# A change to a kernel

A Trainium2 kernel in raw Bass. Each change is traced through the code before it is run; then its result is given, and at the end why.

## The inputs

The reference program's inputs, by name, type and shape:

~~~text
x: float32 [6250, 256]
src: int32 [100000]
dst: int32 [100000]
edge_attr_64: float32 [100000, 64]
L0_gnn_We: float32 [64, 256]
L0_gnn_be: float32 [256]
L0_gnn_W1: float32 [256, 256]
L0_gnn_b1: float32 [256]
L0_gnn_W2: float32 [256, 256]
L0_gnn_b2: float32 [256]
L0_gnn_gamma: float32 [256]
L0_gnn_beta: float32 [256]
L0_mix_ln1_w: float32 [256]
L0_mix_ln1_b: float32 [256]
L0_mix_Wx: float32 [256, 256]
L0_mix_bx: float32 [256]
L0_mix_Wq: float32 [32, 32]
L0_mix_Wk: float32 [32, 32]
L0_mix_Wv: float32 [32, 32]
L0_mix_Wo: float32 [256, 256]
L0_mix_bo: float32 [256]
L0_mix_ln2_w: float32 [256]
L0_mix_ln2_b: float32 [256]
L0_mix_W1: float32 [1024, 256]
L0_mix_b1: float32 [1024]
L0_mix_W2: float32 [256, 1024]
L0_mix_b2: float32 [256]
L0_ffn_W_gat: float32 [256, 16]
L0_ffn_att_src: float32 [4, 4]
L0_ffn_att_dst: float32 [4, 4]
L0_ffn_b_gat: float32 [16]
L0_ffn_ln_gamma: float32 [16]
L0_ffn_ln_beta: float32 [16]
L0_ffn_W1: float32 [4, 256, 512]
L0_ffn_b1: float32 [4, 512]
L0_ffn_W2: float32 [4, 512, 256]
L0_ffn_b2: float32 [4, 256]
L0_ffn_edge_index: int32 [2, 131072]
~~~

## The kernel

This version passes the check below. Parts that the changes do not touch are left out, as marked.

~~~python
import math
import struct
from collections import namedtuple
from contextlib import ExitStack
import concourse.bass as bass
from concourse import mybir
F32 = mybir.dt.float32
BF16 = mybir.dt.bfloat16
I32 = mybir.dt.int32
ALU = mybir.AluOpType
ACT = mybir.ActivationFunctionType
AX = mybir.AxisListType
P = 128
N = 6250
D = 256
KD = D // P
NT = -(-N // P)
# ... lines 18 to 20 left out
B = 8
# ... lines 22 to 30 left out
HEADS = 4
NE = 4
HC = HEADS * NE
ROWC = HEADS + HC
# ... lines 35 to 43 left out
G = 4
NG = NT // G
# ... lines 46 to 52 left out
    def __init__(self, eng, sem, base=0):
        self.eng, self.sem, self.n = eng, sem, base
    def done(self, ins):
        ins.then_inc(self.sem, 1)
        self.n += 1
    def last(self):
        self.eng.wait_ge(self.sem, self.n)
def semaphores(nc, ctx):
    made = []
    def sem(name):
        made.append(nc.alloc_semaphore(name))
        return made[-1]
# ... lines 65 to 69 left out
def build(nc, A, out):
    with ExitStack() as ctx:
        def dram(name, shape, dt=F32):
            return nc.dram_tensor(name, shape, dt).ap()
        def sb(name, shape, dt=F32):
            return ctx.enter_context(nc.sbuf_tensor(name, shape, dt))
        M = {}
# ... lines 77 to 87 left out
        M["xn"] = sb("xn", [P, NT, D])
# ... lines 89 to 105 left out
        with ExitStack() as first:
            def early(name, shape, dt=F32):
                return first.enter_context(nc.sbuf_tensor(name, shape, dt))
# ... lines 109 to 125 left out
def norm_and_indices(nc, A, M):
    ident, eps, xn = M["ident"], M["eps"], M["xn"]
    with ExitStack() as ctx:
        def sb(name, shape, dt=F32):
            return ctx.enter_context(nc.sbuf_tensor(name, shape, dt))
        sem = semaphores(nc, ctx)
# ... lines 132 to 159 left out
        s_out = sem("s_out")
# ... lines 161 to 318 left out
        fill, free, last, held = [0, 0], [0, 0], 1, None
# ... lines 320 to 420 left out
def conv_and_mixer(nc, A, M):
# ... lines 422 to 430 left out
    with ExitStack() as ctx:
        def sb(name, shape, dt=F32):
            return ctx.enter_context(nc.sbuf_tensor("c_" + name, shape, dt))
        sem = semaphores(nc, ctx)
        ps_e = [ctx.enter_context(nc.psum_tensor(f"ps_e{h}", [W1E, HB * D], F32)) for h in range(2)]
        ps_a = ctx.enter_context(nc.psum_tensor("ps_a", [P, 2, 2 * D], F32))
        ps_x = [ctx.enter_context(nc.psum_tensor(f"ps_x{x}", [P, G * P], F32)) for x in range(2)]
# ... lines 438 to 470 left out
        ri = sb("ri", [P, 2, G], I32)
# ... lines 472 to 502 left out
        vv = carve(2, KD, P + 1)
# ... lines 504 to 507 left out
        s_w = sem("s_w_c")
# ... lines 509 to 534 left out
        s_free = [sem(f"s_free_c{x}") for x in range(2)]
# ... lines 536 to 576 left out
        with nc.Block() as block:
# ... lines 578 to 681 left out
            def _(pe):
# ... lines 683 to 714 left out
                def context(n):
                    pe.wait_ge(s_ke, n + 1)
                    full = P if n < NT - 1 else LAST
                    ps_c = ps_x[1][:, 0:KD * (P + 1)].rearrange("p (c n) -> p c n", c=KD)
# ... lines 719 to 852 left out
            def _(act):
# ... lines 854 to 860 left out
                def unit(u):
# ... lines 862 to 900 left out
                    elif u.kind == "y2T":
# ... lines 902 to 905 left out
                        nc.scalar.activation(y2T[:, u.c, 0:w], ps[:, 0:w], ACT.Identity, bias=l2b[:, u.c:u.c + 1], scale=l2w[:, u.c:u.c + 1]).then_inc(s_free[u.bank], 1)
                    elif u.kind == "m1":
# ... lines 908 to 911 left out
                        nc.scalar.activation(hid[:, u.c, 0:w], ps[:, 0:w], ACT.Gelu, bias=mb1[:, u.c:u.c + 1]).then_inc(s_free[u.bank], 1)
                    elif u.kind == "turn":
                        filled(act, u)
                        k = ends_of_turn(i, u.c)[1]
                        nc.scalar.activation(key[:, k, u.d * H:(u.d + 1) * H], ps[:, :], ACT.Copy).then_inc(s_free[u.bank], 1)
# ... lines 917 to 933 left out
                act.dma_start(M["erow"][E2 * ROWC:, :].rearrange("(k c) o -> k (c o)", c=ROWC), none[0:SLOTS, 0:ROWC]).then_inc(s_clr, 16)
# ... lines 935 to 945 left out
            def _(dve):
# ... lines 947 to 959 left out
                nc.vector.memset(vv[:, :, :, P:P + 1], 1.0).then_inc(s_blocks, 1)
# ... lines 961 to 976 left out
                def compare(k):
                    if k >= 2:
                        dve.wait_ge(s_am, NWIN * (k - 1))
                    nc.vector.tensor_tensor(inwin[:, k % 2, :, :], io[0:W1E, None, 0:WIN].broadcast_to([W1E, B, WIN]),
                                            rel[:, k * B:(k + 1) * B][:, :, None].broadcast_to([W1E, B, WIN]), ALU.is_equal).then_inc(s_win, 1)
# ... lines 982 to 997 left out
                def add_window(k):
                    dve.wait_ge(s_nt, k + 1)
                    sums = ps_a[:, k % 2, D:2 * D].rearrange("p (c n) -> p c n", c=KD)
                    for w in range(NWIN):
# ... lines 1002 to 1007 left out
                        nc.vector.tensor_tensor(here, sums[:, :, w * WIN:(w + 1) * WIN], here, ALU.add).then_inc(s_agg, 1)
# ... lines 1009 to 1067 left out
                def listed(part):
                    u = (ends_of_turn(LP, 1)[1] + LC) % 2
                    if part == 0:
# ... lines 1071 to 1075 left out
                        dve.sem_inc(s_below, 1)
                        return
                    nc.vector.tensor_tensor(key[:, 0, :].bitcast(I32), key[:, u, :].bitcast(I32), low13[:, 0:1].broadcast_to([P, C]), ALU.bitwise_and).then_inc(s_list, 1)
# ... lines 1079 to 1095 left out
                def unit(u):
# ... lines 1097 to 1099 left out
                    if u.kind == "n1":
# ... lines 1101 to 1104 left out
                        nc.vector.tensor_tensor(y[:, 0:T, :], xl[:, b, 0:T, :], M["rs1"][:, i * G:i * G + T, None].broadcast_to([P, T, D]), ALU.mult).then_inc(s_y, 1)
                    elif u.kind == "k":
# ... lines 1107 to 1112 left out
                        nc.vector.tensor_reduce(kt[0:full, u.c, :], ps[0:full, 0:T * P].rearrange("p (t s) -> p s t", t=T), AX.X, ALU.max).then_inc(s_free[u.bank], 1)
                        emptied(dve, u)
                        nc.vector.tensor_tensor(kmax[0:full, u.c, :], kmax[0:full, u.c, :], kt[0:full, u.c, :], ALU.max).then_inc(s_km, 1)
                    elif u.kind == "kv":
# ... lines 1117 to 1122 left out
                        nc.vector.tensor_tensor(ke[:, n % 2, :, :], ps[:, :].rearrange("p (c s) -> p c s", c=KD)[:, :, 0:P], top[:, :, :], ALU.subtract).then_inc(s_free[u.bank], 1)
                    elif u.kind == "ctx":
                        filled(dve, u)
                        ps_c = ps[:, 0:KD * (P + 1)].rearrange("p (c n) -> p c n", c=KD)
# ... lines 1127 to 1130 left out
                        nc.vector.scalar_tensor_tensor(kv[:, 1, :], ps_c[:, 1, 0:P], rden[:, 1:2], blocks[:, :], ALU.mult, ALU.mult).then_inc(s_free[u.bank], 1)
                        emptied(dve, u)
                    elif u.kind == "mixw":
# ... lines 1134 to 1137 left out
                        nc.vector.tensor_tensor(mix[:, :, :], ps[:, :].rearrange("p (k n) -> p k n", k=KD), bo[:, None, :].broadcast_to([P, KD, D]), ALU.add).then_inc(s_free[u.bank], 1)
                    elif u.kind == "q":
# ... lines 1140 to 1144 left out
                        nc.vector.tensor_reduce(qm[:, a:a + n], logits, AX.X, ALU.max).then_inc(s_free[u.bank], 1)
                        dve.wait_ge(s_free[u.bank], u.free - 1)
# ... lines 1147 to 1149 left out
                        nc.vector.tensor_tensor(qh, logits, qm[:, a:a + n, None].broadcast_to([P, n, HD]), ALU.subtract).then_inc(s_free[u.bank], 1)
                    elif u.kind == "sm":
# ... lines 1152 to 1158 left out
                        nc.vector.tensor_tensor(qh, qh, qs[:, 0:n, None].broadcast_to([P, n, HD]), ALU.mult).then_inc(s_q, 1)
                    elif u.kind == "mix":
# ... lines 1161 to 1166 left out
                        nc.vector.tensor_tensor(h[:, b, a:e, :], ps[:, 0:(e - a) * D].rearrange("p (t d) -> p t d", d=D), xl[:, b, a:e, :], ALU.add).then_inc(s_free[u.bank], 1)
# ... lines 1168 to 1180 left out
                    elif u.kind == "m2" and u.d == 1:
# ... lines 1182 to 1184 left out
                        nc.vector.tensor_tensor(h[:, b, a:e, :], ps[:, 0:(e - a) * D].rearrange("p (t d) -> p t d", d=D), h[:, b, a:e, :], ALU.add).then_inc(s_free[u.bank], 1)
# ... lines 1186 to 1225 left out
def gine_rest(nc, A, M):
    with ExitStack() as ctx:
        def sb(name, shape, dt=F32):
            return ctx.enter_context(nc.sbuf_tensor(name, shape, dt))
        sem = semaphores(nc, ctx)
        ps_e = [ctx.enter_context(nc.psum_tensor(f"ps_er{h}", [W1E, HB * D], F32)) for h in range(2)]
        ps_a = ctx.enter_context(nc.psum_tensor("ps_ar", [W1E, HB * D], F32))
        we = sb("we_r", [ED + 1, D])
        before = sb("before", [W1E, W1E])
# ... lines 1235 to 1248 left out
        agg = sb("agg_r", [W1E, 2, B, D])
        s_w = sem("s_w")
# ... lines 1251 to 1268 left out
        with nc.Block() as block:
            @block.sync
            def _(sp):
                sp.dma_start(we[0:ED, :], A["We"]).then_inc(s_w, 16)
                sp.dma_start(we[ED:ED + 1, :], mm(A["be"], 1)).then_inc(s_w, 16)
# ... lines 1274 to 1282 left out
            def _(pool):
# ... lines 1284 to 1288 left out
                def gather(i, q):
                    pool.wait_ge(s_const, 2)
                    pool.wait_ge(s_gi, i * 2 + (q + 1))
                    pool.sem_inc(s_pass, 1)
# ... lines 1293 to 1295 left out
                def scatter(i, q):
                    pool.wait_ge(s_si, i * 2 + (q + 1))
                    for b in range(B):
# ... lines 1299 to 1306 left out
                        pool.sem_inc(s_pass, 1)
                        pool.indirect_dma_start(M["agg"], bass.IndirectOffsetOnAxis(ap=sidx[:, q, b:b + 1], axis=0),
                                                agg[:, q, b, :], None, compute_op=ALU.add).then_inc(s_tab[q], 16)
# ... lines 1310 to 1322 left out
            def _(pe):
                pe.wait_ge(s_w, 32)
# ... lines 1325 to 1342 left out
            def _(act):
                with act.Fori(0, S1 // 2) as i:
                    for q in range(2):
# ... lines 1346 to 1349 left out
                        for h in range(2):
# ... lines 1351 to 1353 left out
                            nc.scalar.activation(agg[:, q, h * HB:(h + 1) * HB, :].rearrange("p b d -> p (b d)"), ps_a[:, :], ACT.Copy).then_inc(s_agg, 1)
            @block.vector
            def _(dve):
# ... lines 1357 to 1365 left out
                with dve.Fori(0, S1 // 2) as i:
                    for q in range(2):
# ... lines 1368 to 1375 left out
                        nc.vector.tensor_tensor(same[:, q, :, :], row[:, q, :, :],
                                                dcol[:, :, None].broadcast_to([W1E, B, W1E]), ALU.is_equal).then_inc(s_same[q], 1)
                        dve.wait_ge(s_same[q], i + 1)
                        nc.vector.tensor_tensor(earlier[:, :, :], same[:, q, :, :],
                                                before[:, None, :].broadcast_to([W1E, B, W1E]), ALU.mult).then_inc(s_dve, 1)
                        nc.vector.tensor_scalar(dif[:, :], dcol, -1.0, sparef[:, 0:1], ALU.mult, ALU.add).then_inc(s_dve, 1)
                        dve.wait_ge(s_dve, j + 2)
                        nc.vector.tensor_reduce(cnt[:, :], earlier[:, :, :], AX.X, ALU.max).then_inc(s_dve, 1)
# ... lines 1384 to 1405 left out
def clear_table(nc, M):
    with ExitStack() as ctx:
        sem = semaphores(nc, ctx)
# ... lines 1409 to 1411 left out
        with nc.Block() as block:
# ... lines 1413 to 1425 left out
            def _(sp):
                sp.wait_ge(s_fill, 1)
                sp.dma_start(M["agg"].rearrange("(p r) d -> p r d", p=P), zero[:, None, :].broadcast_to([P, AGR // P, D])).then_inc(s_filled, 16)
                sp.wait_ge(s_filled, 16)
def add_table(nc, M):
    with ExitStack() as ctx:
        sem = semaphores(nc, ctx)
        ag = ctx.enter_context(nc.sbuf_tensor("ag", [P, 2, D], F32))
        ps = [ctx.enter_context(nc.psum_tensor(f"ps_ag{b}", [P, KD, P], F32)) for b in range(2)]
# ... lines 1435 to 1437 left out
        with nc.Block() as block:
            @block.sync
            def _(sp):
                for n in range(NT):
                    if n >= 2:
                        sp.wait_ge(s_turn, n - 1)
                    sp.dma_start(ag[:, n % 2, :], M["agg"][n * P:(n + 1) * P, :]).then_inc(s_ag[n % 2], 16)
# ... lines 1445 to 1467 left out
        self.nc, self.dve, self.key, self.sem = nc, dve, key, sem
        self.k = Chain(dve, sem)
        self.done = [0, 0]
# ... lines 1471 to 1484 left out
        self.done = [self.k.n, self.k.n]
# ... lines 1486 to 1492 left out
    def level(self, level, first, last, flip=None):
# ... lines 1494 to 1510 left out
        self.done = [self.k.n, self.k.n]
class Steps:
    def __init__(self, eng, sem, turn, per, base=0):
        self.eng, self.sem, self.turn, self.per, self.base, self.n = eng, sem, turn, per, base, 0
    def done(self, ins):
        ins.then_inc(self.sem, 1)
        self.n += 1
    def last(self):
        self.eng.wait_ge(self.sem, self.base + self.turn * self.per + self.n)
# ... lines 1520 to 1522 left out
def rsqrt(nc, c, r, v, t, ri, sem):
    c.done(nc.vector.tensor_scalar(r, v, EPS, None, ALU.add))
    c.last()
    c.done(nc.vector.tensor_scalar(v, r, -0.5, None, ALU.mult))
    c.done(nc.vector.tensor_single_scalar(ri, r.bitcast(I32), 1, ALU.logical_shift_right))
    c.last()
    c.done(nc.vector.tensor_scalar(r.bitcast(I32), ri, -1.0, float(0x5F3759DF), ALU.mult, ALU.add))
    for step in range(3):
        c.last()
        c.done(nc.vector.tensor_tensor(t, r, r, ALU.mult))
        c.last()
        c.done(nc.vector.tensor_tensor(t, t, v, ALU.mult))
        c.last()
        m = nc.vector.scalar_tensor_tensor(r, t, 1.5, r, ALU.add, ALU.mult)
        if step < 2:
            c.done(m)
    m.then_inc(sem, 1)
# ... lines 1540 to 1544 left out
        T, nT = G if i < NG else 1, G if n < NG else 1
        body(i // 2, i % 2, T, *[(lambda f=f: f(n // 2, n % 2, nT)) if n <= NG else (lambda: None) for f in ahead])
def nodes(nc, A, M):
    xn, ident = M["xn"], M["ident"]
    W = G * P
    groups = range(NG + 1)
    with ExitStack() as ctx:
        def sb(name, shape, dt=F32):
            return ctx.enter_context(nc.sbuf_tensor("g_" + name, shape, dt))
        sem = semaphores(nc, ctx)
        gw1, gw2, mb2, wgat, att, gb1, gb2, gg, gb = (M[n] for n in ("gw1", "gw2", "mb2", "wgat", "att", "gb1", "gb2", "gg", "gb"))
# ... lines 1556 to 1605 left out
        with nc.Block() as block:
# ... lines 1607 to 1622 left out
            def _(pool):
                nc.gpsimd.tensor_tensor(gb[:, :], gb[:, :], mb2[:, :], ALU.add).then_inc(s_add, 1)
                pool.wait_ge(s_add, 1)
                def rest_of(i):
# ... lines 1627 to 1631 left out
                    pool.sem_inc(s_pass, 1)
# ... lines 1633 to 1635 left out
                    nc.gpsimd.tensor_tensor(om[:, b, 0:T, :], om[:, b, 0:T, :], gb[:, None, :].broadcast_to([P, T, D]), ALU.add).then_inc(s_add, 1)
                def weigh(i):
                    b, T = i % 2, tiles(i)
                    pool.wait_ge(s_hn, i + 1)
                    nc.gpsimd.tensor_tensor(hn[:, b, 0:T, :], hn[:, b, 0:T, :], gg[:, None, :].broadcast_to([P, T, D]), ALU.mult).then_inc(s_gn, 1)
# ... lines 1641 to 1749 left out
            def _(dve):
# ... lines 1751 to 1787 left out
                def summed(i):
# ... lines 1789 to 1791 left out
                    nc.vector.tensor_tensor(xn[:, span(i), :], hn[:, b, 0:T, :], om[:, b, 0:T, :], ALU.add).then_inc(s_x, 1)
                    dve.wait_ge(s_x, i + 1)
                    dve.sem_inc(s_sum, 1)
# ... lines 1795 to 1797 left out
                def rows(i):
# ... lines 1799 to 1805 left out
                    nc.vector.tensor_tensor(ha[:, b, 0:T, 1, :], ph, att[:, 1, None, :].broadcast_to([P, T, HC]), ALU.mult).then_inc(s_hr, 1)
                    dve.wait_ge(s_hr, i + 1)
                    d.last()
                    for a, dst in ((0, M["rows"][:, span(i), 0:HEADS]), (1, M["adst"][:, span(i), :])):
                        nc.vector.tensor_reduce(dst, ha[:, b, 0:T, a, :].rearrange("p t (m e) -> p t m e", e=NE), AX.X, ALU.add).then_inc(s_hd, 1)
# ... lines 1811 to 1824 left out
def gat_edges_and_experts(nc, A, M):
# ... lines 1826 to 1833 left out
    with ExitStack() as ctx:
        def sb(name, shape, dt=F32):
            return ctx.enter_context(nc.sbuf_tensor(name, shape, dt))
        sem = semaphores(nc, ctx)
# ... lines 1838 to 1845 left out
        eo = sb("eo4", [P, 2, G, D])
# ... lines 1847 to 1875 left out
        s_w = [sem(f"s_w4{e}") for e in range(NE)]
        s_b1 = sem("s_b14")
        s_m = sem("s_m4")
        s_ge = sem("s_ge4")
# ... lines 1880 to 1885 left out
        with nc.Block() as block:
            @block.gpsimd
            def _(pool):
# ... lines 1889 to 1893 left out
                def gather(j, r):
                    pool.wait_ge(s_idx[r], j * 16 + 16)
                    pool.sem_inc(s_go, 1)
                    pool.wait_ge(s_put[r], j * 16)
                    pool.sem_inc(s_go, 1)
# ... lines 1899 to 1902 left out
                with pool.Fori(0, last) as j:
                    pool.wait_ge(s_pace, j + 1)
                    pool.sem_inc(s_go, 1)
# ... lines 1906 to 1912 left out
            def _(sp):
# ... lines 1914 to 1923 left out
                for e in range(NE):
                    sp.dma_start(w1[:, e, :, :], A["eW1"][e].rearrange("(k p) n -> p k n", p=P)).then_inc(s_w[e], 16)
                    sp.dma_start(w2[:, e, :, :], A["eW2"][e].rearrange("(k p) n -> p k n", p=P)).then_inc(s_w[e], 16)
                    sp.dma_start(b2[:, e, :], A["eb2"][e].partition_broadcast(P)).then_inc(s_w[e], 16)
# ... lines 1928 to 1934 left out
                for r in range(R):
                    sp.wait_ge(s_put[r], 16 * (last + 1))
                    sp.sem_inc(s_end, 1)
            @block.tensor
            def _(pe):
                def up(u, e, at, w):
                    for c in range(KE):
                        n = u * KE + c
                        if n >= KE - 1:
                            pe.wait_ge(s_ge, n - (KE - 1) + 1)
# ... lines 1945 to 1954 left out
                def down(u, e, b, T):
                    pe.wait_ge(s_ge, u * KE + KE)
# ... lines 1957 to 1964 left out
                pe.sem_inc(s_n, 2)
                pe.wait_ge(s_w[0], 48)
                up(0, 0, at(0), W)
                for e in range(NE):
# ... lines 1969 to 1978 left out
                    if e + 1 < NE:
                        pe.wait_ge(s_w[e + 1], 48)
# ... lines 1981 to 1996 left out
            def _(act):
                def rise(u, e, b, w):
                    act.wait_ge(s_n, u + 1)
                    for c in range(KE):
                        act.wait_ge(s_m, u * KE + (c + 1))
                        nc.scalar.activation(hid[:, b, c, 0:w], ps_m[(u * KE + c) % (KE - 1)][:, 0:w], ACT.Gelu,
                                             bias=b1[:, e * KE + c:e * KE + c + 1]).then_inc(s_ge, 1)
                def store(u, e, b, i, T):
                    act.wait_ge(s_e, u + 3)
                    act.dma_start(M["eo_dram"][:, bass.ds(i * G, T), e, :], eo[:, b, 0:T, :]).then_inc(s_st[b], 16)
                act.sem_inc(s_st[0], 16)
                act.sem_inc(s_st[1], 16)
# ... lines 2009 to 2030 left out
            def _(dve):
# ... lines 2032 to 2047 left out
                def spread(u):
# ... lines 2049 to 2052 left out
                    nc.vector.tensor_tensor(hot_hi[:, b, 0:n, :], cols[:, None, 0:NHI].broadcast_to([P, n, NHI]),
                                            hi[:, at][:, :, None].broadcast_to([P, n, NHI]), ALU.is_equal).then_inc(s_hi, 1)
                    dve.wait_ge(s_hi, u + 1)
                    nc.vector.tensor_tensor(hot_lo[:, b, 0:n, :], cols[:, None, :].broadcast_to([P, n, P]),
                                            lo[:, at][:, :, None].broadcast_to([P, n, P]), ALU.is_equal).then_inc(s_hot, 1)
# ... lines 2058 to 2064 left out
                def offsets():
# ... lines 2066 to 2075 left out
                    z.done(nc.vector.tensor_reduce(M["most"][:, 0:1], M["deg"][:, 0:NT], AX.X, ALU.max))
                    z.last()
                    dve.sem_inc(s_most, 1)
                def give(u, e, b, m, T):
                    dve.wait_ge(s_n, u + 3)
                    dve.wait_ge(s_st[b], m * 16 + 16)
                    nc.vector.tensor_tensor(eo[:, b, 0:T, :], ps_n[b][:, 0:T, :], b2[:, e, None, :].broadcast_to([P, T, D]), ALU.add).then_inc(s_e, 1)
                    dve.sem_inc(s_pace, 1)
                dve.sem_inc(s_e, 2)
                dve.sem_inc(s_pace, AHEAD)
                lists()
                spread(0)
                for e in range(NE):
                    n = e * NG
                    dve.wait_ge(s_w[e], 48)
# ... lines 2091 to 2093 left out
                            give(j * 2 + (n + b), e, b, j + n // 2, G)
                for e in range(NE):
                    u = NE * NG + e
                    add_degrees(u, e % 2)
                    give(u, e, e % 2, u // 2, 1)
                dve.sem_inc(s_pace, E2 // (R * P * MB))
                offsets()
                dve.wait_ge(s_most, 2)
                z.done(nc.vector.tensor_scalar(M["mosti"][:, :], M["most"][:, 1:2], 1.0, None, ALU.max))
# ... lines 2103 to 2109 stand in the diff
        sem = semaphores(nc, ctx)
        el = sb("el", [P, 2, G, K * ROWC])
        start = sb("start5", [P, NT])
        end = sb("end5", [P, NT])
        starti = sb("starti5", [P, NT], I32)
        left = sb("left5", [P, NT])
        slot = sb("slot5", [P, K], I32)
        slotf = sb("slotf5", [P, K])
        mask = sb("mask5", [P, NT, K])
        shift = sb("shift5", [P, NT, K, HEADS])
        e = sb("e5", [P, G, K + 1, HEADS])
        mn = sb("mn", [P, G, HEADS])
        pr = sb("pr5", [P, 2, G, K + 1, ROWC])
        m = sb("m5", [P, NT, HEADS])
        sums = sb("sums5", [P, NT, ROWC])
        den = sb("den5", [P, NT, HEADS])
        bgat, fg, fb = (sb(n + "_r5", [P, HC]) for n in ("bgat", "fg", "fb"))
        fbm = sb("fbm5", [P, NE])
        v = sb("v5", [P, NT])
        r = sb("r5", [P, NT])
        t1 = sb("t15", [P, NT])
        ri = sb("ri5", [P, NT], I32)
        sc = sb("sc5", [P, NT, NE])
# ... lines 2133 to 2139 stand in the diff
        a1 = spare[:, NT * HC:2 * NT * HC].rearrange("p (t c) -> p t c", c=HC)
        wins = spare[:, 2 * NT * HC:3 * NT * HC].rearrange("p (t a b) -> p t a b", a=NE, b=NE)
# ... lines 2142 to 2147 stand in the diff
        s_round = sem("s_round5")
        s_el = [sem(f"s_el{b}") for b in range(2)]
        s_eo = [sem(f"s_eo{b}") for b in range(EB)]
        s_d = sem("s_d5")
        s_dl = sem("s_dl5")
        s_dc = sem("s_dc5")
        s_sub = sem("s_sub5")
        s_exp = sem("s_exp5")
        s_sum = sem("s_sum5")
        s_read = [sem(f"s_read5{b}") for b in range(2)]
        s_gs = sem("s_gs5")
        s_ge = sem("s_ge5")
        s_gd = sem("s_gd5")
# ... lines 2161 to 2175 stand in the diff
            most = nc.values_load(M["mosti"][0:1, 0:1], engines=[eng.engine], min_val=0, max_val=E2,
                                  skip_runtime_bounds_check_because="it is a number of in-edges, of which there are E2")
            return (most + (SLOTS - 1)) // SLOTS
        with nc.Block() as block:
            @block.sync
# ... lines 2181 to 2194 stand in the diff
                    for i, T in groups():
# ... lines 2196 to 2213 stand in the diff
                with pool.Fori(0, rounds(pool)) as turn:
                    pool.wait_ge(s_round, turn + 1)
                    pool.sem_inc(s_go, 1)
                    for i, T in groups():
                        b = i % 2
                        pool.wait_ge(s_read[b], turn * USES[b] + (i // 2 + 1))
                        pool.sem_inc(s_go, 1)
                        for t in range(T):
                            pool.indirect_dma_start(el[:, b, t, :], None, M["erow"],
                                                    bass.IndirectOffsetOnAxis(ap=starti[:, i * G + t:i * G + t + 1], axis=0)).then_inc(s_el[b], 16)
                for i, T in groups():
                    pool.wait_ge(s_out[i % EB], i // EB + 1)
                    rows, p = (T * P, P) if T == G else (LAST, LAST)
                    pool.dma_start(out[i * (G * P):i * (G * P) + rows, :].rearrange("(t p) d -> p t d", p=p), accs(i)[0:p, 0:T, :]).then_inc(s_st[i % 4], 16)
                for b in range(4):
                    pool.wait_ge(s_st[b], 16 * ((NG + 4 - b) // 4))
            @block.tensor
            def _(pe):
                for i, T in groups():
                    pe.wait_ge(s_eo[i % EB], landed(i))
                    if i >= 2:
# ... lines 2235 to 2242 stand in the diff
            @block.vector
            def _(dve):
                c = Chain(dve, s_d)
                a = M["rows"][:, :, 0:HEADS]
                c.done(nc.vector.tensor_copy(start[:, :], M["off"][:, 0:NT]))
                c.done(nc.vector.tensor_copy(left[:, :], M["deg"][:, 0:NT]))
                for b in range(2):
                    dve.sem_inc(s_read[b], 1)
                dve.sem_inc(s_sum, 1)
                c.last()
                def begin(turn):
                    nc.vector.tensor_scalar(starti[:, :], start[:, :], float(ROWC), None, ALU.mult).then_inc(s_round, 1)
                def shifts(s):
                    s.done(nc.vector.tensor_tensor(mask[:, :, :], slotf[:, None, :].broadcast_to([P, NT, K]), left[:, :, None].broadcast_to([P, NT, K]), ALU.is_ge))
# ... lines 2257 to 2259 left out
                    s.done(nc.vector.tensor_tensor(shift[:, :, :, :], mask[:, :, :, None].broadcast_to([P, NT, K, HEADS]),
                                                   M["adst"][:, :, None, :].broadcast_to([P, NT, K, HEADS]), ALU.add))
                def scores(i, T, s, turn):
                    b = i % 2
                    here = slice(i * G, i * G + T)
                    row = el[:, b, 0:T, :].rearrange("p t (k c) -> p t k c", c=ROWC)
# ... lines 2266 to 2268 left out
                    s.done(nc.vector.tensor_tensor(le, row[:, :, :, 0:HEADS], shift[:, here, :, :], ALU.add))
# ... lines 2270 to 2272 left out
                    s.done(nc.vector.tensor_reduce(mn[:, 0:T, :], le.rearrange("p t k h -> p t h k"), AX.X, ALU.max))
# ... lines 2274 to 2276 left out
                    s.done(nc.vector.tensor_tensor(e[:, 0:T, K, :], m[:, here, :], mn[:, 0:T, :], ALU.subtract))
                    s.done(nc.vector.tensor_tensor(le, le, mn[:, 0:T, None, :].broadcast_to([P, T, K, HEADS]), ALU.subtract))
                    s.last()
                    nc.vector.tensor_copy(m[:, here, :], mn[:, 0:T, :]).then_inc(s_sub, 1)
                def weigh(i, T, s, turn):
# ... lines 2282 to 2292 left out
                    s.done(nc.vector.tensor_tensor(pr[:, b, 0:T, K, 0:HC].rearrange("p t (h c) -> p t h c", c=NE),
                                                   sums[:, here, 0:HC].rearrange("p t (h c) -> p t h c", c=NE),
                                                   scale[:, :, :, None].broadcast_to([P, T, HEADS, NE]), ALU.mult))
                    s.last()
                    s.done(nc.vector.tensor_tensor(scale, scale, sums[:, here, HC:ROWC], ALU.mult))
                def add_up(i, T, s, turn):
# ... lines 2299 to 2307 left out
                    nc.vector.tensor_tensor(sums[:, here, :], pr[:, b, 0:T, 0, :], pr[:, b, 0:T, K, :], ALU.add).then_inc(s_sum, 1)
                begin(0)
                c.done(nc.vector.tensor_tensor(den[:, :, :], a, M["adst"][:, :, :], ALU.add))
# ... lines 2311 to 2313 left out
                c.done(nc.vector.tensor_copy(sums[:, :, 0:HC], M["rows"][:, :, HEADS:ROWC]))
                c.done(nc.vector.memset(sums[:, :, HC:ROWC], 1.0))
                c.last()
                c.done(nc.vector.scalar_tensor_tensor(m[:, :, :], den[:, :, :], 0.2, den[:, :, :], ALU.mult, ALU.max))
                for x in range(NE):
                    if x:
                        c.done(nc.vector.memset(low[:, x, 0:x], 1.0))
                    c.done(nc.vector.memset(low[:, x, x:], 0.0))
                dve.sem_inc(s_exp, 1)
                c.last()
                with dve.Fori(0, rounds(dve)) as turn:
# ... lines 2325 to 2328 left out
                    s.done(nc.vector.tensor_scalar(left[:, :], left[:, :], -float(K), None, ALU.add))
                    s.last()
                    for i, T in groups():
                        scores(i, T, s, turn)
                        if i:
                            add_up(i - 1, G, s, turn)
                        weigh(i, T, s, turn)
                    add_up(NG, 1, s, turn)
# ... lines 2337 to 2412 stand in the diff
                combine(NG, 1)
def layout(inputs):
    import numpy as np
    t = lambda a: np.ascontiguousarray(np.asarray(a))
    col = lambda a: np.ascontiguousarray(np.asarray(a).reshape(-1, P).T)
    tail = lambda a, v: np.pad(np.asarray(a), (0, E1P - E1), constant_values=v)
    g, m, f = "L0_gnn_", "L0_mix_", "L0_ffn_"
    return {
        "x": t(inputs["x"]), "src": tail(inputs["src"], 0), "dst": tail(inputs["dst"], 1 << 20),
        "eaT": t(np.pad(np.asarray(inputs["edge_attr_64"]).T, ((0, 0), (0, E1P - E1)))),
        "We": t(inputs[g + "We"]), "be": t(inputs[g + "be"]), "gW1": t(inputs[g + "W1"]), "gb1": col(inputs[g + "b1"]),
        "gW2": t(inputs[g + "W2"]), "gb2": t(inputs[g + "b2"]), "gg": t(inputs[g + "gamma"]), "gb": t(inputs[g + "beta"]),
        "l1w": col(inputs[m + "ln1_w"]), "l1b": col(inputs[m + "ln1_b"]), "l2w": col(inputs[m + "ln2_w"]), "l2b": col(inputs[m + "ln2_b"]),
        "WxT": t(np.asarray(inputs[m + "Wx"]).T), "bx": col(inputs[m + "bx"]), "WqT": t(np.asarray(inputs[m + "Wq"]).T),
        "WkT": t(np.asarray(inputs[m + "Wk"]).T), "WvT": t(np.asarray(inputs[m + "Wv"]).T),
        "WoT": t(np.asarray(inputs[m + "Wo"]).T), "bo": t(inputs[m + "bo"]),
        "mW1T": t(np.asarray(inputs[m + "W1"]).T), "mb1": col(inputs[m + "b1"]), "mW2T": t(np.asarray(inputs[m + "W2"]).T), "mb2": t(inputs[m + "b2"]),
        "Wgat": t(inputs[f + "W_gat"]), "asrc": t(inputs[f + "att_src"]), "adst": t(inputs[f + "att_dst"]), "bgat": t(inputs[f + "b_gat"]),
        "fg": t(inputs[f + "ln_gamma"]), "fb": t(inputs[f + "ln_beta"]), "eW1": t(inputs[f + "W1"]), "eb1": col(inputs[f + "b1"]),
# ... lines 2432 to 2444 left out
~~~

## The check

Each version is built for the chip and then run in the instruction-level simulator with its race detector on. The run must end, and the outputs must be finite and agree with the reference within bounds. A version can fail by a data race, a semaphore race, a deadlock, NaN or inf, wrong values, a read of memory that it has not written, or a refusal by the build. The simulator fills memory that was never written with NaN and refuses most reads of bytes that still belong to an earlier tile.

## Change 1, to the kernel above

~~~diff
--- before.py
+++ after.py
@@ -2103,7 +2103,8 @@
                 z.last()
 def attend_and_combine(nc, A, M, out):
     K = SLOTS
-    EB = 4
+    EB = 5
+    HALF = NG // 2
     with ExitStack() as ctx:
         def sb(name, shape, dt=F32):
             return ctx.enter_context(nc.sbuf_tensor(name, shape, dt))
@@ -2133,7 +2134,7 @@
         low = sb("low5", [P, NE, NE])
         sel = sb("sel5", [P, NT, NE])
         g = sb("g5", [P, NT, NE])
-        eo = sb("eo5", [P, EB, G, NE, D])
+        eo4 = sb("eo5", [P, EB - 1, G, NE, D])
         ps_c = [ctx.enter_context(nc.psum_tensor(f"ps_c5{b}", [P, G, D], F32)) for b in range(2)]
         spare = shift[:, :, :, :].rearrange("p t k h -> p (t k h)")
         agg = spare[:, 0:NT * HC].rearrange("p (t c) -> p t c", c=HC)
@@ -2142,6 +2143,7 @@
         ties = spare[:, 3 * NT * HC:4 * NT * HC].rearrange("p (t a b) -> p t a b", a=NE, b=NE)
         assert HC == NE * NE and 4 * HC + 2 <= K * HEADS
         dgm = spare[:, 4 * NT * HC:4 * NT * HC + G * (NE - 1) * P].rearrange("p (t x n) -> p t x n", t=G, n=P)
+        eo_el = el[:, :, :, :].rearrange("p b t c -> p (b t c)")[:, 0:G * NE * D].rearrange("p (t x d) -> p t x d", t=G, d=D)
         acc = pr[:, :, :, :, :].rearrange("p b t k c -> p (b t k c)")[:, 0:4 * G * D].rearrange("p (b t d) -> p b t d", b=4, d=D)
         s_w = sem("s_w5")
         s_slot = sem("s_slot5")
@@ -2161,15 +2163,21 @@
         s_out = [sem(f"s_out5{b}") for b in range(EB)]
         s_st = [sem(f"s_st5{b}") for b in range(4)]
         s_go = sem("s_go5")
+        s_free = sem("s_free5")
         s_dg = sem("s_dg5")
         s_dr2 = sem("s_dr25")
         s_pc = sem("s_pc5")
         def accs(i):
             return acc[:, i % 4, :, :]
+        def eos(i):
+            return eo4[:, i % EB, :, :, :] if i % EB < EB - 1 else eo_el
         USES = [NG // 2 + 1, NG // 2]
         READS = [16 * (NG // 2 * G + 1), 16 * (NG // 2 * G)]
         def landed(i):
-            return 16 * (NE + i // EB)
+            return 16 * ((NE if i % EB < EB - 1 else 1) + i // EB)
+        parts = [(0, HALF * G), (HALF * G, NT)]
+        AFTER = 2
+        SPLIT = [1, 2, 2, 2]
         def groups():
             return [(i, G if i < NG else 1) for i in range(NG + 1)]
         def rounds(eng):
@@ -2181,14 +2189,16 @@
             def _(sp):
                 for t, name in ((bgat, "bgat"), (fg, "fg"), (fb, "fb")):
                     sp.dma_start(t[:, :], A[name].partition_broadcast(P)).then_inc(s_w, 16)
-                for i in range(EB):
+                for i in range(EB - 1):
                     for x in range(NE):
-                        n = 1 + (i * NE + x) * (NG - 2) // (EB * NE)
+                        n = 1 + (i * NE + x) * (NG - 2) // ((EB - 1) * NE)
                         sp.wait_ge(s_read[n % 2], n // 2 + 2)
-                        sp.dma_start(eo[:, i, :, x, :], M["eo_dram"][:, i * G:i * G + G, x, :]).then_inc(s_eo[i], 16)
-                for i, T in groups()[EB:]:
-                    sp.wait_ge(s_out[i % EB], i // EB)
-                    sp.dma_start(eo[:, i % EB, 0:T, :, :], M["eo_dram"][:, i * G:i * G + T, :, :]).then_inc(s_eo[i % EB], 16)
+                        sp.dma_start(eo4[:, i, :, x, :], M["eo_dram"][:, i * G:i * G + G, x, :]).then_inc(s_eo[i], 16)
+                sp.wait_ge(s_free, 1)
+                for i, T in groups()[EB - 1:]:
+                    if i >= EB:
+                        sp.wait_ge(s_out[i % EB], i // EB)
+                    sp.dma_start(eos(i)[:, 0:T, :, :], M["eo_dram"][:, i * G:i * G + T, :, :]).then_inc(s_eo[i % EB], 16)
             @block.scalar
             def _(act):
                 with act.Fori(0, rounds(act)) as turn:
@@ -2196,18 +2206,19 @@
                         act.wait_ge(s_sub, turn * (NG + 1) + (i + 1))
                         act.wait_ge(s_sum, turn * (NG + 1) + max(i, 1))
                         nc.scalar.activation(pr[:, i % 2, 0:T, :, HC:ROWC], e[:, 0:T, :, :], ACT.Exp).then_inc(s_exp, 1)
-                act.wait_ge(s_gs, 1)
-                nc.scalar.activation(g[:, :, :], g[:, :, :], ACT.Exp).then_inc(s_ge, 1)
+                for h, (a, b) in enumerate(parts):
+                    act.wait_ge(s_gs, h + 1)
+                    nc.scalar.activation(g[:, a:b, :], g[:, a:b, :], ACT.Exp).then_inc(s_ge, 1)
                 def spread(i, T):
                     for t in range(T):
                         n = i * G + t
                         if n >= G:
                             act.wait_ge(s_dr2, n - G + 1)
-                        for x in range(1, NE):
+                        for x in range(SPLIT[t], NE):
                             y = nc.scalar.activation(dgm[:, t, x - 1, :], M["ident"][:, :], ACT.Copy, scale=g[:, n, x:x + 1])
                         y.then_inc(s_dg, 1)
-                act.wait_ge(s_gd, 1)
                 for i, T in groups():
+                    act.wait_ge(s_gd, 1 if i < HALF else 2)
                     spread(i, T)
             @block.gpsimd
             def _(pool):
@@ -2235,8 +2246,8 @@
                         pe.wait_ge(s_out[(i - 2) % EB], (i - 2) // EB + 1)
                     for t in range(T):
                         pe.wait_ge(s_dg, i * G + t + 1)
-                        for x in range(1, NE):
-                            y = pe.matmul(ps_c[i % 2][:, t, :], dgm[:, t, x - 1, :], eo[:, i % EB, t, x, :], start=(x == 1), stop=(x == NE - 1))
+                        for x in range(SPLIT[t], NE):
+                            y = pe.matmul(ps_c[i % 2][:, t, :], dgm[:, t, x - 1, :], eos(i)[:, t, x, :], start=(x == SPLIT[t]), stop=(x == NE - 1))
                         y.then_inc(s_dr2, 1)
                     pe.wait_ge(s_dr2, i * G + T)
                     pe.sem_inc(s_pc, 1)
@@ -2337,76 +2348,91 @@
                     dve.wait_ge(s_sum, turn * (NG + 1) + (NG + 2))
                     begin(turn + 1)
                     s.end(True)
-                c.done(nc.vector.tensor_scalar(den[:, :, :], sums[:, :, HC:ROWC], 1e-16, None, ALU.add))
+                dve.sem_inc(s_free, 1)
+                dve.wait_ge(s_w, 48)
+                c.done(nc.vector.tensor_reduce(fbm[:, :], fb[:, :].rearrange("p (h c) -> p c h", c=NE), AX.X, ALU.add))
                 c.last()
-                c.done(nc.vector.reciprocal(den[:, :, :], den[:, :, :]))
-                c.last()
-                c.done(nc.vector.tensor_tensor(agg[:, :, :].rearrange("p t (h c) -> p t h c", c=NE), sums[:, :, 0:HC].rearrange("p t (h c) -> p t h c", c=NE),
-                                               den[:, :, :, None].broadcast_to([P, NT, HEADS, NE]), ALU.mult))
-                dve.wait_ge(s_w, 48)
-                c.last()
+                c.done(nc.vector.tensor_scalar(fbm[:, :], fbm[:, :], 1.0 / HEADS, None, ALU.mult))
                 def rowwise(x, y, op):
-                    c.done(nc.vector.tensor_tensor(x[:, :, :], x[:, :, :], y, op))
-                    c.last()
-                c.done(nc.vector.tensor_reduce(fbm[:, :], fb[:, :].rearrange("p (h c) -> p c h", c=NE), AX.X, ALU.add))
-                rowwise(agg, bgat[:, None, :].broadcast_to([P, NT, HC]), ALU.add)
-                c.done(nc.vector.tensor_reduce(v[:, :], agg[:, :, :], AX.X, ALU.add))
-                c.last()
-                c.done(nc.vector.tensor_scalar(v[:, :], v[:, :], 1.0 / HC, None, ALU.mult))
-                c.last()
-                rowwise(agg, v[:, :, None].broadcast_to([P, NT, HC]), ALU.subtract)
-                c.done(nc.vector.tensor_tensor(a1[:, :, :], agg[:, :, :], agg[:, :, :], ALU.mult))
-                c.last()
-                c.done(nc.vector.tensor_reduce(v[:, :], a1[:, :, :], AX.X, ALU.add))
-                c.last()
-                c.done(nc.vector.tensor_scalar(v[:, :], v[:, :], 1.0 / HC, None, ALU.mult))
-                c.last()
-                rsqrt(nc, c, r[:, :], v[:, :], t1[:, :], ri[:, :], s_d)
-                c.n += 1
-                c.last()
-                c.done(nc.vector.tensor_scalar(r[:, :], r[:, :], 1.0 / HEADS, None, ALU.mult))
-                rowwise(agg, fg[:, None, :].broadcast_to([P, NT, HC]), ALU.mult)
-                c.done(nc.vector.tensor_scalar(fbm[:, :], fbm[:, :], 1.0 / HEADS, None, ALU.mult))
-                c.done(nc.vector.tensor_reduce(sc[:, :, :], agg[:, :, :].rearrange("p t (h c) -> p t c h", c=NE), AX.X, ALU.add))
-                c.last()
-                rowwise(sc, r[:, :, None].broadcast_to([P, NT, NE]), ALU.mult)
-                rowwise(sc, fbm[:, None, :].broadcast_to([P, NT, NE]), ALU.add)
-                col = sc[:, :, None, :].broadcast_to([P, NT, NE, NE])
-                rowe = sc[:, :, :, None].broadcast_to([P, NT, NE, NE])
-                c.done(nc.vector.tensor_tensor(wins[:, :, :, :], col, rowe, ALU.is_gt))
-                c.done(nc.vector.tensor_tensor(ties[:, :, :, :], col, rowe, ALU.is_equal))
-                c.done(nc.vector.tensor_reduce(v[:, :], sc[:, :, :], AX.X, ALU.max))
-                c.last()
-                c.done(nc.vector.tensor_tensor(ties[:, :, :, :], ties[:, :, :, :], low[:, None, :, :].broadcast_to([P, NT, NE, NE]), ALU.mult))
-                nc.vector.tensor_tensor(g[:, :, :], sc[:, :, :], v[:, :, None].broadcast_to([P, NT, NE]), ALU.subtract).then_inc(s_gs, 1)
-                c.last()
-                c.done(nc.vector.tensor_tensor(wins[:, :, :, :], wins[:, :, :, :], ties[:, :, :, :], ALU.add))
-                c.last()
-                c.done(nc.vector.tensor_reduce(sel[:, :, :], wins[:, :, :, :], AX.X, ALU.add))
-                c.last()
-                c.done(nc.vector.tensor_scalar(sel[:, :, :], sel[:, :, :], 1.5, None, ALU.is_lt))
-                c.last()
-                dve.wait_ge(s_ge, 1)
-                rowwise(g, sel[:, :, :], ALU.mult)
-                c.done(nc.vector.tensor_reduce(v[:, :], g[:, :, :], AX.X, ALU.add))
-                c.last()
-                c.done(nc.vector.reciprocal(r[:, :], v[:, :]))
-                c.last()
-                rowwise(g, r[:, :, None].broadcast_to([P, NT, NE]), ALU.mult)
-                dve.sem_inc(s_gd, 1)
+                    c.done(nc.vector.tensor_tensor(x, x, y, op))
+                    c.last()
+                def scored(h):
+                    o, p = parts[h]
+                    n = p - o
+                    dn, ag, sq, vv, rr, ss = den[:, o:p, :], agg[:, o:p, :], a1[:, o:p, :], v[:, o:p], r[:, o:p], sc[:, o:p, :]
+                    wn, ti, gg = wins[:, o:p, :, :], ties[:, o:p, :, :], g[:, o:p, :]
+                    c.done(nc.vector.tensor_scalar(dn, sums[:, o:p, HC:ROWC], 1e-16, None, ALU.add))
+                    c.last()
+                    c.done(nc.vector.reciprocal(dn, dn))
+                    c.last()
+                    c.done(nc.vector.tensor_tensor(ag.rearrange("p t (h c) -> p t h c", c=NE), sums[:, o:p, 0:HC].rearrange("p t (h c) -> p t h c", c=NE),
+                                                   dn[:, :, :, None].broadcast_to([P, n, HEADS, NE]), ALU.mult))
+                    c.last()
+                    rowwise(ag, bgat[:, None, :].broadcast_to([P, n, HC]), ALU.add)
+                    c.done(nc.vector.tensor_reduce(vv, ag, AX.X, ALU.add))
+                    c.last()
+                    c.done(nc.vector.tensor_scalar(vv, vv, 1.0 / HC, None, ALU.mult))
+                    c.last()
+                    rowwise(ag, vv[:, :, None].broadcast_to([P, n, HC]), ALU.subtract)
+                    c.done(nc.vector.tensor_tensor(sq, ag, ag, ALU.mult))
+                    c.last()
+                    c.done(nc.vector.tensor_reduce(vv, sq, AX.X, ALU.add))
+                    c.last()
+                    c.done(nc.vector.tensor_scalar(vv, vv, 1.0 / HC, None, ALU.mult))
+                    c.last()
+                    rsqrt(nc, c, rr, vv, t1[:, o:p], ri[:, o:p], s_d)
+                    c.n += 1
+                    c.last()
+                    c.done(nc.vector.tensor_scalar(rr, rr, 1.0 / HEADS, None, ALU.mult))
+                    rowwise(ag, fg[:, None, :].broadcast_to([P, n, HC]), ALU.mult)
+                    c.done(nc.vector.tensor_reduce(ss, ag.rearrange("p t (h c) -> p t c h", c=NE), AX.X, ALU.add))
+                    c.last()
+                    rowwise(ss, rr[:, :, None].broadcast_to([P, n, NE]), ALU.mult)
+                    rowwise(ss, fbm[:, None, :].broadcast_to([P, n, NE]), ALU.add)
+                    col = ss[:, :, None, :].broadcast_to([P, n, NE, NE])
+                    rowe = ss[:, :, :, None].broadcast_to([P, n, NE, NE])
+                    c.done(nc.vector.tensor_reduce(vv, ss, AX.X, ALU.max))
+                    c.done(nc.vector.tensor_tensor(wn, col, rowe, ALU.is_gt))
+                    c.done(nc.vector.tensor_tensor(ti, col, rowe, ALU.is_equal))
+                    c.last()
+                    nc.vector.tensor_tensor(gg, ss, vv[:, :, None].broadcast_to([P, n, NE]), ALU.subtract).then_inc(s_gs, 1)
+                    c.done(nc.vector.tensor_tensor(ti, ti, low[:, None, :, :].broadcast_to([P, n, NE, NE]), ALU.mult))
+                    c.last()
+                    c.done(nc.vector.tensor_tensor(wn, wn, ti, ALU.add))
+                    c.last()
+                    c.done(nc.vector.tensor_reduce(sel[:, o:p, :], wn, AX.X, ALU.add))
+                    c.last()
+                    c.done(nc.vector.tensor_scalar(sel[:, o:p, :], sel[:, o:p, :], 1.5, None, ALU.is_lt))
+                    c.last()
+                    dve.wait_ge(s_ge, h + 1)
+                    rowwise(gg, sel[:, o:p, :], ALU.mult)
+                    c.done(nc.vector.tensor_reduce(vv, gg, AX.X, ALU.add))
+                    c.last()
+                    c.done(nc.vector.reciprocal(rr, vv))
+                    c.last()
+                    rowwise(gg, rr[:, :, None].broadcast_to([P, n, NE]), ALU.mult)
+                    dve.sem_inc(s_gd, 1)
                 def first_expert(i, T):
                     dve.wait_ge(s_eo[i % EB], landed(i))
                     if i >= 4:
                         dve.wait_ge(s_st[i % 4], 16 * (i // 4))
-                    for t in range(T):
-                        n = i * G + t
-                        z.done(nc.vector.scalar_tensor_tensor(accs(i)[:, t, :], eo[:, i % EB, t, 0, :], g[:, n, 0:1], M["xn"][:, n, :], ALU.mult, ALU.add))
+                    for x in range(max(SPLIT[:T])):
+                        if x:
+                            z.last()
+                        for t in range(T):
+                            n = i * G + t
+                            if x < SPLIT[t]:
+                                z.done(nc.vector.scalar_tensor_tensor(accs(i)[:, t, :], eos(i)[:, t, x, :], g[:, n, x:x + 1],
+                                                                      accs(i)[:, t, :] if x else M["xn"][:, n, :], ALU.mult, ALU.add))
                 def combine(i, T):
                     dve.wait_ge(s_pc, i + 1)
-                    dve.wait_ge(s_dc, i * G + T)
+                    z.last()
                     nc.vector.tensor_tensor(accs(i)[:, 0:T, :], ps_c[i % 2][:, 0:T, :], accs(i)[:, 0:T, :], ALU.add).then_inc(s_out[i % EB], 1)
                 z = Chain(dve, s_dc)
+                scored(0)
                 for i, T in groups():
+                    if i == AFTER:
+                        scored(1)
                     first_expert(i, T)
                     if i:
                         combine(i - 1, G)
~~~

### Trace

1. The hunks, in order.
   - `EB = 5`, `HALF = NG // 2`. NT = 49 and NG = 12, so HALF = 6.
   - `eo` becomes `eo4` with EB - 1 = 4 slots. The buffer keeps its size.
   - `eo_el` is a new fifth slot: the first G*NE*D = 4096 floats of `el`.
   - `s_free` is new, `s_eo` and `s_out` get five members, and `eos`, `landed`, `parts` = [(0,24),(24,49)], `AFTER = 2` and `SPLIT = [1,2,2,2]` are added or altered.
   - Sync queue: four slots are preloaded, then groups 4..12 are loaded after `s_free`.
   - ScalarE: two Exp instructions on halves of `g`, each behind `s_gs`. The spread starts at `SPLIT[t]`, and its wait on `s_gd` depends on the group.
   - TensorE: the matmuls start at `SPLIT[t]` and read `eos(i)`.
   - VectorE: the gate block becomes `scored(h)`, `first_expert` takes one or two experts, `combine` uses `z.last()`, and `scored(1)` moves into the group loop.

2. Shapes and space. `eo4` is 4*4*4*256 = 16384 floats, as before, so SBUF does not grow. `el` holds 2*4*K*20 = 160K floats, and `eo_el` needs 4096, so K >= 26. The value of `SLOTS` is left out. The existing `acc` view needs 160(K+1) >= 4096, so K >= 25. Only K = 25 would satisfy the old views and break the new one. Nothing printed points to that value, so a small doubt remains. The view flattens whole contiguous dims and keeps the partition in dim 0, so it is a legal operand.

3. Does the load into `eo_el` overwrite live gather data? The load for group 4 follows `sp.wait_ge(s_free, 1)`. The increment stands after the turn loop, in which VectorE waits for `s_sum` to reach `turn * (NG + 1) + (NG + 2)`. That is 14 after turn 0: one from the start plus 13 `add_up` calls. Each `add_up` consumes products formed from the gathered rows, and VectorE waits for each gather before using it. The gather loop issues nothing beyond the turns. The inner lines of `weigh` are left out, but the printed order closes this.

4. Counts of the expert loads.
   - Slot 0 gets four DMAs for group 0, 64, and `landed(0)` = 16*4 = 64.
   - Group 4 uses slot 4: one DMA, `landed(4)` = 16.
   - Group 5 uses slot 0: `landed(5)` = 80, after `s_out[0]` >= 1, given by `combine(0)`.
   - Group 9 uses slot 4: `landed(9)` = 32, after `s_out[4]` >= 1, from `combine(4)`.
   - Group 12 uses slot 2: `landed(12)` = 96, after `s_out[2]` >= 2, from groups 2 and 7.

   All agree. The preload waits reach n = 1 + 15*10//16 = 10, so they ask for `s_read[0]` >= 7. The printed `USES[0]` is 7 per turn on top of the initial 1, so 8 arrive in the first turn.

5. `scored(0)` on columns 0..23. `fbm` is reduced, waited on, scaled, and then waited on again by many `c.last()` calls before `rowwise(ss, fbm...)`. `vv`, `wn` and `ti` are made and then waited on before `gg` is written with `.then_inc(s_gs, 1)`. `vv` is later overwritten by the reduce over `gg`. Could that race with the subtraction that read it? The reduce comes after `dve.wait_ge(s_ge, 1)`, which needs ScalarE's Exp, which needs `s_gs` >= 1, the subtraction's own completion. Closed. `s_gs` is 1, ScalarE performs the first Exp, `s_ge` is 1, VectorE finishes and raises `s_gd` to 1.

6. ScalarE after its first Exp. The code is
   `for h, (a, b) in enumerate(parts): act.wait_ge(s_gs, h + 1)`
   followed by the Exp. At h = 1 it waits for `s_gs` >= 2. Both trips stand ahead of `for i, T in groups():`, which holds the waits on `s_gd` and all calls of `spread`. No `spread(0, T)` is therefore issued until `s_gs` is 2. Who supplies the second increment, and when?

7. VectorE's final loop, by hand.
   - Before it: `scored(0)`, `s_gs` = 1.
   - i = 0: not AFTER. `first_expert(0)` waits `s_eo[0]` >= 64, which arrives. Experts 0 and 1 are added, with `z.last()` between. `if i` is false.
   - i = 1: not AFTER. `first_expert(1)` waits `s_eo[1]` >= 64, which arrives. Then `combine(0, G)` runs: `dve.wait_ge(s_pc, 1)`.
   - i = 2: `scored(1)` would be called, and inside it comes the second `.then_inc(s_gs, 1)`.

   The second increment of `s_gs` stands behind the wait for `s_pc` >= 1 in the same instruction stream.

8. TensorE for group 0. It waits `s_eo[0]`, which is met. There is no `i >= 2` wait. At t = 0 comes `pe.wait_ge(s_dg, i * G + t + 1)`, which is `s_dg` >= 1. `pe.sem_inc(s_pc, 1)` comes only after the four tiles, behind `pe.wait_ge(s_dr2, 4)`. The only printed increment of `s_dg` is `y.then_inc(s_dg, 1)` in ScalarE's `spread`.

9. Does the split of experts give VectorE a path that raises `s_dg` itself? `first_expert` increments only `s_dc` through `z`. For t = 0, `SPLIT[0]` = 1 leaves experts 1, 2 and 3 to ScalarE and TensorE, and the other tiles leave experts 2 and 3. Every tile needs ScalarE's diagonals, group 0 included.

10. The cycle is complete:
    - VectorE holds at `s_pc` >= 1 with `s_gs` = 1.
    - TensorE holds at `s_dg` >= 1 with `s_dg` = 0.
    - ScalarE holds at `s_gs` >= 2, whose increment is in `scored(1)`, behind VectorE's wait.

    Could ScalarE pass over its blocked wait to the spread? The Trainium skill gives each engine its own instruction stream and program counter, and describes the ScalarE and VectorE queues as strict FIFO. A `wait_ge` ahead of the spread holds it. The old code had one Exp and one gate block before any combine, so it had no such loop. Another count for `AFTER` does matter: with 0 or 1, `scored(1)` would precede `combine(0)`, but the printed value is 2.

11. The remaining places.
    - `accs(i)` reuses `pr`, whose last reads feed the waited `s_sum`.
    - `combine` waits `z.last()`, which covers the in-place accumulation and the reads of `eos(i)` before `s_out`.
    - `start=(x == SPLIT[t])` starts each tile's PSUM group at its first matmul, and each tile's group is closed before the next opens.
    - ScalarE's `dgm` lies beyond 4*NT*HC of `spare`, apart from `agg`, `a1`, `wins` and `ties`, so `scored(1)` would not touch it.
    - The stores wait `s_out[i % EB]` >= i//EB + 1, matching the new EB.

12. Weighing. Up to the block, no access was found unordered and no count off. The cycle depends on no timing and not on the number of turns: the three streams stop in group 0 in every schedule. The only competitor is a build refusal if `SLOTS` were 25, which nothing supports. The forecast is that the kernel stops with ScalarE at `s_gs` >= 2, TensorE at `s_dg` >= 1 and VectorE at `s_pc` >= 1.

Verdict before the run: it deadlocks (chance of passing: 2 in 100).

### Result

The version deadlocked.

~~~text
DeadlockException: Deadlock detected!
simulate(): machine quiescent with 50 timeline(s) still parked — deadlock:
  core 0 I-22589: parked on SemWait { wait: SyncWait { sync_type: semaphore, id: 121, ant_name: Some("s_out50"), wait_mode: sem_ge_imm, wait_value: Some(1), wait_reg: None }, receive_overhead_ns: 0 }
  core 0 I-22690: parked on SemWait { wait: SyncWait { sync_type: semaphore, id: 118, ant_name: Some("s_gs5"), wait_mode: sem_ge_imm, wait_value: Some(2), wait_reg: None }, receive_overhead_ns: 8 }
  core 0 I-23084: parked on SemWait { wait: SyncWait { sync_type: semaphore, id: 121, ant_name: Some("s_out50"), wait_mode: sem_ge_imm, wait_value: Some(1), wait_reg: None }, receive_overhead_ns: 8 }
[cut]
~~~

## Trying a fix

Steps 6 to 10 found it: `s_gs5` >= 2 is ScalarE's second gate wait. The two `s_out50` >= 1 waits fit the Sync load of group 5 and the Pool store of group 0, both downstream of `combine(0)`. The message is cut there.

~~~diff
--- before.py
+++ after.py
@@ -2207,7 +2207,9 @@
                         act.wait_ge(s_sum, turn * (NG + 1) + max(i, 1))
                         nc.scalar.activation(pr[:, i % 2, 0:T, :, HC:ROWC], e[:, 0:T, :, :], ACT.Exp).then_inc(s_exp, 1)
-                for h, (a, b) in enumerate(parts):
+                def gate(h):
+                    a, b = parts[h]
                     act.wait_ge(s_gs, h + 1)
                     nc.scalar.activation(g[:, a:b, :], g[:, a:b, :], ACT.Exp).then_inc(s_ge, 1)
+                gate(0)
                 def spread(i, T):
                     for t in range(T):
@@ -2219,4 +2221,6 @@
                         y.then_inc(s_dg, 1)
                 for i, T in groups():
+                    if i == AFTER:
+                        gate(1)
                     act.wait_ge(s_gd, 1 if i < HALF else 2)
                     spread(i, T)
~~~

`spread(0)` and `spread(1)` now precede the wait for `s_gs` >= 2, so TensorE can finish group 0 and `combine(0)` can release `scored(1)`. Spreading group 1 needs only group 0's matmuls. The second Exp writes columns 24 to 48, while the diagonals of groups 0 and 1 read columns 0 to 7. Counts stay the same. The remaining risk is a race over `el` or its reused space that the deadlock hid. Chance of passing: 87 in 100.

The patched version passed the check.

The pass confirms the cycle as the cause. The patch cures it; the two hunks were not tested apart, and the patched version was not run on a chip. The halved gates, the fifth slot and the expert split all stay. ScalarE still spreads group 2 only after the second gate, although its columns 8 to 11 need only the first. `gate(1)` could stand directly before `spread(1)` instead, since `combine(0)` needs only the diagonals of group 0.

## Why change 1 failed

A stream cannot pass its own wait, so it must issue, ahead of a wait, whatever work of its own the producer needs in order to reach the awaited increment. Before the change, one gate block and one Exp preceded all combining, so the increment that ScalarE awaited did not lie behind a combine. The debugging page of the Trainium skill lists unsatisfiable waits as a cause of hangs, so a chip would hang too.

The trace in hindsight. The forecast was right; steps 6, 7 and 10 decided it, and they hold. Recounted: `s_sum` is 14 after turn 0, the last preload has n = 10 and asks for 7, `landed` gives 64, 16, 80, 32 and 96, and `eo_el` needs K at least 26.

The run settles that the build accepted the kernel, so the views doubted in step 2 fitted. Steps 2 and 3 rested partly on left-out lines: the value of `SLOTS`, and the inner lines of `scores`, `weigh` and `add_up`. No wait of VectorE for a gather, which step 3 asserts, is printed. The increments of `s_read` within the turns, behind step 4, are left out as well; only the first one for each buffer is printed. The patched version's pass shows that the deadlock hid no second fault that the check finds, the reuse of `el` included.

To carry over. When one-time work is split in halves and the second half's producer moves into a pipelined loop, check that each consumer engine's wait for that half stands after whatever work of that same engine the producer needs in order to reach its increment. Walk all the engines through the first groups with semaphore values.
